# A change to a kernel

A Trainium2 kernel in raw Bass. Each change is traced through the code before it is run; then its result is given, and at the end why.

## The inputs

From the reference program:

~~~python
kernel_name = 'mk_decoder_postln_d1_seqx_r8_5469e0'
~~~

The reference program's inputs, by name, type and shape:

~~~text
x: float32 [16, 64, 512]
ctx_4096: float32 [16, 64, 512]
L0_attn_Wq: float32 [512, 512]
L0_attn_Wk: float32 [512, 128]
L0_attn_Wv: float32 [512, 128]
L0_attn_Wo: float32 [512, 512]
L0_xattn_Wq: float32 [512, 64]
L0_xattn_Wkv: float32 [1024, 64]
L0_xattn_Wout: float32 [64, 512]
L0_xattn_b_out: float32 [64]
L0_xattn_g: float32 [1, 64, 1]
L0_ffn_gate_w: float32 [16, 512]
L0_ffn_bias: float32 [16]
L0_ffn_Wg: float32 [16, 256, 512]
L0_ffn_Wu: float32 [16, 256, 512]
L0_ffn_Wd: float32 [16, 512, 256]
L0_ffn_Sg: float32 [256, 512]
L0_ffn_Su: float32 [256, 512]
L0_ffn_Sd: float32 [512, 256]
~~~

## The kernel

This version passes the check below. Parts that the changes do not touch are left out, as marked.

~~~python
from contextlib import ExitStack
import concourse.bass as bass
import concourse.mybir as mybir
import numpy as np
F32, F16, BF16, U32 = mybir.dt.float32, mybir.dt.float16, mybir.dt.bfloat16, mybir.dt.uint32
ALU = mybir.AluOpType
ACT = mybir.ActivationFunctionType
AX = mybir.AxisListType
B, S, H = 16, 64, 512
PAIRS = B // 2
HC = H // 128
NHQ, NHKV, D = 32, 8, 16
# ... lines 13 to 15 left out
E, TOPK, I = 16, 4, 256
EPS = 1e-5
WS = 64.0
NEG = -1e30
LANES, SUBS = 96, 2
BLOCK = LANES * SUBS
BLOCKS = -(-((B * S * TOPK + E * (BLOCK - 1)) // BLOCK) // 2) * 2
TILES = SUBS * BLOCKS
LEAST = -(-B * S * TOPK // (2 * BLOCK))
SEL_STEP, PAIRS_STEP, ROWS_STEP, TABLES_STEP = 9, 23, 27, 36
WEXP = 2 * I * HC + H * I // 128
# ... lines 27 to 30 left out
def decoder_layer(nc, d):
    ctx = ExitStack()
    with ctx:
        def sb(name, shape, dt=F32):
            return ctx.enter_context(nc.sbuf_tensor(name, shape, dt))
        pairs_stack = ExitStack()
        def sb_pairs(name, shape, dt=F32):
            return pairs_stack.enter_context(nc.sbuf_tensor(name, shape, dt))
        def sem(name):
            return ctx.enter_context(nc.semaphore(name))
# ... lines 41 to 43 left out
        xres = sb("xres", [128, PAIRS, H])
# ... lines 45 to 48 left out
        before = sb("before", [128, E, E])
# ... lines 50 to 104 left out
        qsum = sb_pairs("qsum", [128, 8, XH])
        qrec = sb_pairs("qrec", [128, 8, XH])
        q_e = sb_pairs("q_e", [128, 2, H])
# ... lines 108 to 114 stand in the diff
        osq = sb_pairs("osq", [128, H])
        ort = sb_pairs("ort", [128, H])
        y2 = sb_pairs("y2", [128, H])
        st2 = sb_pairs("st2", [128, 6])
        mv2 = sb_pairs("mv2", [128, 2])
        ln2 = sb_pairs("ln2", [128, 1])
        rstd2 = sb_pairs("rstd2", [128, 1])
# ... lines 122 to 128 stand in the diff
        px = ctx.enter_context(nc.psum_tensor("px", [128, 1024], F32))
        pgu = pk[:].rearrange("p (i c) -> p i c", i=2)
        py = px[:].rearrange("p (i c) -> p i c", i=2)
        pzt = pf[:, 0:256]
        s_const, s_wraw, s_wqkv, s_wh, s_wl = (sem(n) for n in ("s_const", "s_wraw", "s_wqkv", "s_wh", "s_wl"))
        s_setv, s_setp, s_seta = sem("s_setv"), sem("s_setp"), sem("s_seta")
        s_ld_xt, s_ld_x, s_ld_c, s_ld_ct = (sem(n) for n in ("s_ld_xt", "s_ld_x", "s_ld_c", "s_ld_ct"))
        s_xh, s_xl, s_qkv, s_rope, s_vbd = (sem(n) for n in ("s_xh", "s_xl", "s_qkv", "s_rope", "s_vbd"))
        s_qkt, s_qts, s_kbd, s_sc = (sem(n) for n in ("s_qkt", "s_qts", "s_kbd", "s_sc"))
        s_amax, s_asub, s_aexp, s_asum, s_arec = (sem(n) for n in ("s_amax", "s_asub", "s_aexp", "s_asum", "s_arec"))
        s_anorm, s_pt, s_pts, s_pv, s_ot, s_wo = (sem(n) for n in ("s_anorm", "s_pt", "s_pts", "s_pv", "s_ot", "s_wo"))
        s_ln1, s_rs1 = sem("s_ln1"), sem("s_rs1")
        s_ch, s_cl, s_x1h, s_x1l = (sem(n) for n in ("s_ch", "s_cl", "s_x1h", "s_x1l"))
        s_kmm, s_kmax, s_kexp, s_ktr, s_kts = (sem(n) for n in ("s_kmm", "s_kmax", "s_kexp", "s_ktr", "s_kts"))
        s_kx, s_kxs, s_m, s_krec, s_mts = (sem(n) for n in ("s_kx", "s_kxs", "s_m", "s_krec", "s_mts"))
        s_qmm, s_qmax, s_qsub, s_qexp, s_qsum, s_qrec = (sem(n) for n in ("s_qmm", "s_qmax", "s_qsub", "s_qexp", "s_qsum", "s_qrec"))
        s_qnorm, s_qtr, s_xq = (sem(n) for n in ("s_qnorm", "s_qtr", "s_xq"))
        s_fin, s_oc, s_osq, s_var, s_vln, s_rst = (sem(n) for n in ("s_fin", "s_oc", "s_osq", "s_var", "s_vln", "s_rst"))
# ... lines 147 to 158 stand in the diff
            iteration(1, True, True, True)
            with eng.Fori(2, PAIRS - 1) as j:
                iteration(j, True, True, True)
# ... lines 162 to 176 left out
        with nc.Block() as block:
            @block.sync
            def _(sp):
                def load_xt(j):
                    if due(j):
                        sp.wait_ge(s_xl, j)
                    sp.dma_start(xt_st[:], d["xt"][bass.ds(j, 1)].rearrange("o p c t -> (o p) c t")).then_inc(s_ld_xt, 16)
                def load_x(j):
                    if due(4 * j - 3):
                        sp.wait_ge(s_ln1, 4 * j - 3)
                    sp.dma_start(x_st[:], d["x"][bass.ds(j, 1)].rearrange("o p h -> (o p) h")).then_inc(s_ld_x, 16)
# ... lines 188 to 202 left out
                def store_x2(j):
                    sp.wait_ge(s_x2st, j + 1)
                    if due(16 * j):
                        sp.wait_ge(s_x2w, 16 * j)
                    sp.dma_start(x2_rows[bass.ds(128 * j, 128)], xres[:, bass.ds(j, 1), :].rearrange("p o h -> p (o h)")).then_inc(s_x2w, 16)
                sp.dma_start(w_in[:], d["wqkv"]).then_inc(s_wqkv, 16)
                load_xt(0)
                for name, tile in CONSTS:
                    sp.dma_start(tile[:], d[name]).then_inc(s_const, 16)
                for name, tile in RAW:
                    sp.dma_start(tile[:], d[name]).then_inc(s_wraw, 16)
                load_c(0)
                load_x(0)
                load_xt(1)
                iteration(0, 1)
                iteration(1, 1)
# ... lines 219 to 226 stand in the diff
                store_x2(PAIRS - 3)
# ... lines 228 to 234 stand in the diff
                    pe.wait_ge(s_xh, j + 1)
                    pe.wait_ge(s_xl, j + 1)
# ... lines 237 to 441 left out
            def _(act):
# ... lines 443 to 551 left out
                def score_out(j):
                    act.wait_ge(s_gate, j + 1)
                    act.activation(score[:, bass.ds(j, 1), :].rearrange("p o e -> p (o e)"), pf[:, 0:E], ACT.Copy,
                                   scale=-1 / WS).then_inc(s_score, 1)
# ... lines 556 to 633 left out
            def _(dve):
# ... lines 635 to 731 left out
                def norm2(j):
# ... lines 733 to 735 left out
                    dve.tensor_scalar(x2_st[:], y2[:], mv2[:, 0:1], rstd2[:], ALU.subtract, ALU.mult).then_inc(s_ln2, 1)
                def x2t_lo(j):
                    dve.wait_ge(s_xfh, j + 1)
                    dve.tensor_tensor(xf_l[:, bass.ds(j, 1)].rearrange("p o c t -> p (o c t)"), pf[:],
                                      xf_h[:, bass.ds(j, 1)].rearrange("p o c t -> p (o c t)"), ALU.subtract).then_inc(s_xfl, 1)
                def setup():
                    dve.wait_ge(s_const, 16 * len(CONSTS))
                    dve.tensor_copy(mask_q[:], mask_q_in).then_inc(s_setv, 1)
                    dve.tensor_copy(mask_k[:], mask_k_in).then_inc(s_setv, 1)
                    dve.wait_ge(s_wraw, 16 * len(RAW))
                    dve.tensor_reduce(bmean[:], xvec[:, 2:2 + XD], AX.X, ALU.add).then_inc(s_setv, 1)
                    dve.wait_ge(s_seta, SETA)
                    for raw, hi, lo in ((xw_in[:, 0, :], xwq_h[:], xwq_l[:]), (gw_in[:], gw_h[:], gw_l[:])):
                        dve.scalar_tensor_tensor(lo, raw, WS, hi, ALU.mult, ALU.subtract).then_inc(s_setv, 1)
                    dve.scalar_tensor_tensor(xwk_l[:], xw_in[:, 1, :], -1.0, xwk_h[:], ALU.mult, ALU.subtract).then_inc(s_setv, 1)
                def setup_values():
# ... lines 752 to 760 stand in the diff
                                          pmean[rows, :].unsqueeze(2).to_broadcast([64, XH, XD]), ALU.subtract).then_inc(s_setv, 1)
                def attention(j):
# ... lines 763 to 766 left out
                    dve.wait_ge(s_setv, SETM)
# ... lines 768 to 773 left out
                def iteration(j, attend, keys, prev):
                    for u in range(8):
# ... lines 776 to 806 left out
                            if u == 5:
                                a_total(j + 1, 1)
# ... lines 809 to 815 stand in the diff
                    dve.wait_ge(s_wh, c // 2 + 1)
                    dve.scalar_tensor_tensor(wqkv_l[:, c:c + 2, :], w_in[:, c:c + 2, :], WS, wqkv_h[:, c:c + 2, :],
                                             ALU.mult, ALU.subtract).then_inc(s_wl, 1)
                walk(dve, attention, iteration)
            @block.gpsimd
            def _(pool):
                def a_norm(j, b):
                    pool.wait_ge(s_arec, 2 * j + b + 1)
                    pool.tensor_tensor(prob[:, b], prob[:, b], arec[:, b, :].unsqueeze(2).to_broadcast([128, 16, S]),
                                       ALU.mult).then_inc(s_anorm, 1)
                def q_norm(j, u):
                    pool.wait_ge(s_qrec, 8 * j + u + 1)
                    q = q_e[:, u % 2, :].rearrange("p (h d) -> p h d", d=XD)
                    pool.tensor_tensor(q, q, qrec[:, u, :].unsqueeze(2).to_broadcast([128, XH, XD]),
                                       ALU.mult).then_inc(s_qnorm, 1)
                def keep_x2(j):
                    pool.wait_ge(s_ln2, 4 * j + 4)
                    pool.wait_ge(s_x2t, j + 1)
                    pool.tensor_copy(xres[:, bass.ds(j, 1), :].rearrange("p o h -> p (o h)"), x2_st[:]).then_inc(s_x2st, 1)
# ... lines 835 to 911 left out
        rstd3 = sb("rstd3", [128, PAIRS, 1])
        y3 = sb("y3", [128, 4, H])
        GUC = 2 * I * HC
        gu_raw = sb("gu_raw", [128, 2, GUC])
        dn_raw = sb("dn_raw", [128, 2, WEXP - GUC])
        sh_h = sb("sh_h", [128, WEXP], F16)
        sh_l = sb("sh_l", [128, WEXP], F16)
        tri = sb("tri", [128, 128], F16)
        count = sb("count", [128, 128])
        token = sb("token", [128, PAIRS])
# ... lines 922 to 935 left out
        wk = sb("wk", [128, PAIRS, TOPK])
        place = sb("place", [128, PAIRS, E])
# ... lines 938 to 954 stand in the diff
        ysb = sb("ysb", [128, 2 * SUBS, H])
        bg = sb("bg", [128, 2, BLOCK])
# ... lines 957 to 963 stand in the diff
        s_xt, s_gxh, s_gxl, s_guh, s_gul, s_dnh, s_dnl, s_stage, s_yo, s_add = (
            sem(n) for n in ("s_xt", "s_gxh", "s_gxl", "s_guh", "s_gul", "s_dnh", "s_dnl", "s_stage", "s_yo", "s_add"))
# ... lines 966 to 976 stand in the diff
        GU = [pk[:, 0:512], pk[:, 512:1024], px[:, 0:512], px[:, 512:1024]]
# ... lines 978 to 989 stand in the diff
                def load_gu(b, s):
                    e = sp.value_load(owner_i[0:1, bass.ds(b, 1)], min_val=0, max_val=E - 1)
                    sp.dma_start(gu_raw[:, s], d["wgu"][bass.ds(e * 128, 128)]).then_inc(s_ldgu[s], 16)
# ... lines 993 to 1002 stand in the diff
                            sp.wait_ge(s_gul, 4 * p + 2 * h + 4)
                            sp.sem_inc(s_passed_sp, 1)
                            load_gu(2 * p + h + 3, 1 - h)
                        if not last:
# ... lines 1007 to 1031 stand in the diff
                for sent in s_out:
                    sp.wait_ge(sent, 16 * (PAIRS // 4))
            @block.tensor
            def _(pe):
                def shared(tiles):
                    first, behind = tiles[0], tiles[-1] + 1
                    for i in range(first, behind + 2):
# ... lines 1039 to 1053 left out
                        if i >= first + 2:
                            pe.wait_ge(h_zl, i - 1)
                            if i >= 4:
                                pe.wait_ge(s_acc, i - 3)
                            for n, (x, w) in enumerate(((z_h, sh_h), (z_h, sh_l), (z_l, sh_h))):
                                for c in range(2):
# ... lines 1060 to 1066 stand in the diff
                    pe.matmul(pa[:, 16 * k:128], ones[:], sel[:, 0:PAIRS - k, :].rearrange("p i e -> p (i e)"),
                              start=False, stop=(k == PAIRS - 1))
                for k in range(PAIRS):
                    mm = pe.matmul(pa[:, 512:512 + E], ones[:], sel[:, k, :], start=(k == 0), stop=(k == PAIRS - 1))
                mm.then_inc(s_pos, 1)
                pe.wait_ge(s_shl, 3)
                shared(EARLY)
                for k in range(PAIRS * TOPK):
                    if k % (PAIRS * TOPK // 2) == 0:
# ... lines 1076 to 1082 stand in the diff
                    q = SUBS * h + sub
                    for c in range(HC):
                        mm = pe.transpose(XT[q % 2][:, LANES * c:LANES * c + LANES], xg[0:LANES, q, 128 * c:128 * c + 128],
                                          ident[0:LANES, 0:LANES])
                    mm.then_inc(s_xt, 1)
# ... lines 1088 to 1103 left out
                def pair(p, first, last):
                    for h in range(2):
                        pe.wait_ge(s_gxl, 2 * SUBS * p + SUBS * h + SUBS)
                        pe.wait_ge(s_gul, 4 * p + 2 * h + 2)
                        if not (first and h == 0):
                            pe.wait_ge(s_z, 2 * p + h)
                        gate_up(h)
                        for sub in range(SUBS):
                            if not (last and h == 1):
                                if h == 0:
                                    pe.wait_ge(s_ldx[SUBS + sub], 16 * p + 16)
                                else:
                                    pe.wait_ge(s_ldx[sub], 16 * p + 32)
                                pe.wait_ge(s_gxl, 2 * SUBS * p + SUBS * h + SUBS + sub - 1)
                                turn_x(1 - h, sub)
                        for sub in range(SUBS):
                            if not (first and h == 0):
                                if sub == 0:
                                    pe.wait_ge(s_zl, 2 * p + h)
                                    pe.wait_ge(s_dnl, 2 * p + h)
                                if not (first and h == 1 and sub < 2):
                                    pe.wait_ge(s_yo, 2 * SUBS * p + SUBS * h - SUBS + sub - 1)
                                project(1 - h, sub)
# ... lines 1127 to 1143 left out
                pe.wait_ge(s_yo, 2 * SUBS * n)
                shared(LATE)
            @block.scalar
            def _(act):
                act.wait_ge(s_route, 2)
                act.activation(score[:], score[:], ACT.Exp).then_inc(s_sco, 1)
                act.wait_ge(s_ldsh, 16)
                for lo, hi in SHARED:
                    act.activation(sh_h[:, lo:hi], sh_raw[:, lo:hi], ACT.Copy, scale=WS).then_inc(s_shh, 1)
                def shared(tiles):
                    first, behind = tiles[0], tiles[-1] + 1
                    for i in range(first, behind + 1):
                        if i < behind:
# ... lines 1157 to 1159 left out
                            act.activation(sg[:, i % 2, :], pgu[:, i % 2, 0:I], ACT.Silu, scale=1 / WS).then_inc(h_sg, 1)
                        if i > first:
                            act.wait_ge(h_zt, i)
                            if i >= 3:
                                act.wait_ge(h_y, i - 2)
                            act.activation(z_h[:, (i - 1) % 2].rearrange("p c t -> p (c t)"), pzt[:], ACT.Copy).then_inc(h_zh, 1)
# ... lines 1166 to 1173 stand in the diff
                def split_dn(s):
                    act.activation(w_h[:, s, GUC:WEXP], dn_raw[:, s], ACT.Copy, scale=WS).then_inc(s_dnh, 1)
                def split_x(h, sub):
                    act.activation(xg_h[:, h, :, LANES * sub:LANES * sub + LANES],
                                   XT[(SUBS * h + sub) % 2][:, 0:HC * LANES].rearrange("p (c t) -> p c t", c=HC), ACT.Copy).then_inc(s_gxh, 1)
                def out(h, sub):
                    q = SUBS * h + sub
                    act.activation(ysb[0:LANES, q], YB[q % 2][0:LANES], ACT.Copy, scale=1 / (WS * ZS)).then_inc(s_yo, 1)
                def pair(p, first, second, last):
                    for h in range(2):
                        if not (last and h == 1):
                            if h == 0:
                                act.wait_ge(s_ldgu[1], 16 * p + 16)
                            else:
                                act.wait_ge(s_ldgu[0], 16 * p + 32)
                            if not (first and h == 0):
                                act.wait_ge(s_gu, 4 * p + 2 * h)
                            split_gu(1 - h, 0)
                            split_gu(1 - h, 1)
                        act.wait_ge(s_lddn[h], 16 * p + 16)
                        if not first:
                            act.wait_ge(s_y, 2 * SUBS * p + SUBS * h - SUBS)
                        split_dn(h)
                        act.wait_ge(s_gu, 4 * p + 2 * h + 1)
                        if not (first and h == 0):
                            act.wait_ge(s_z, 2 * p + h)
                        act.activation(bg[:], gate_t, ACT.Silu, scale=1 / WS).then_inc(s_sg, 1)
                        if not (last and h == 1):
                            for sub in range(SUBS):
                                act.wait_ge(s_xt, 2 * SUBS * p + SUBS * h + SUBS + sub + 1)
                                split_x(1 - h, sub)
                        act.wait_ge(s_z, 2 * p + h + 1)
                        act.activation(bz_h[:, h], bz[:], ACT.Copy).then_inc(s_zh, 1)
                        if not (first and h == 0):
                            for sub in range(SUBS):
                                act.wait_ge(s_y, 2 * SUBS * p + SUBS * h - SUBS + sub + 1)
                                if h == 1 and not first:
                                    act.wait_ge(s_sty[sub], 16 * p)
                                if h == 0 and not second:
                                    act.wait_ge(s_sty[SUBS + sub], 16 * p - 16)
                                out(1 - h, sub)
                act.wait_ge(s_route, PAIRS_STEP)
# ... lines 1216 to 1221 left out
                for sub in range(SUBS):
                    act.wait_ge(s_xt, sub + 1)
# ... lines 1224 to 1228 left out
                pair(n - 1, False, False, True)
                for sub in range(SUBS):
                    act.wait_ge(s_y, 2 * SUBS * n - SUBS + sub + 1)
                    act.wait_ge(s_sty[SUBS + sub], 16 * n - 16)
                    out(1, sub)
# ... lines 1234 to 1254 stand in the diff
                def step(ins):
                    nonlocal steps
                    ins.then_inc(s_route, 1)
                    steps += 1
                    dve.wait_ge(s_route, steps)
                choices = [128, PAIRS, TOPK, E]
                def route(part):
                    if part == 0:
# ... lines 1263 to 1269 left out
                        for i in range(PAIRS):
                            dve.wait_ge(s_max, i + 1)
# ... lines 1272 to 1278 stand in the diff
                        step(dve.tensor_tensor(sel[:], pick[:, :, 0, :], pick[:, :, 1, :], ALU.add))
                        assert steps == SEL_STEP
                    if part == 1:
                        step(dve.tensor_reduce(total[:], top[:, :, 0:TOPK], AX.X, ALU.add))
# ... lines 1283 to 1302 left out
                        assert steps == ROWS_STEP
                    if part == 2:
                        step(dve.scalar_tensor_tensor(place[:], begin[:].unsqueeze(1).to_broadcast([128, PAIRS, E]), float(BLOCK),
                                                      pa[:, 0:128].rearrange("p (i e) -> p i e", e=E), ALU.mult, ALU.add))
# ... lines 1307 to 1313 stand in the diff
                        step(dve.scalar_tensor_tensor(lane[:], tile_in[:], -float(LANES), slot[:], ALU.mult, ALU.add))
                    if part == 4:
                        n = PAIRS * TOPK
                        dve.tensor_tensor(at_tile[:], count_h[:, 0:TILES].unsqueeze(1).to_broadcast([128, n, TILES]),
                                          tile_in[:].rearrange("p i k -> p (i k)").unsqueeze(2).to_broadcast([128, n, TILES]),
                                          ALU.is_equal).then_inc(s_put, 1)
                    if part == 5:
                        for half in range(2):
                            a, b = PAIRS // 2 * half, PAIRS // 2 * (half + 1)
                            m = PAIRS // 2 * TOPK
                            dve.tensor_tensor(at_lane[:, TOPK * a:TOPK * b], count_h[:, 0:LANES].unsqueeze(1).to_broadcast([128, m, LANES]),
                                              lane[:, a:b].rearrange("p i k -> p (i k)").unsqueeze(2).to_broadcast([128, m, LANES]),
                                              ALU.is_equal).then_inc(s_put, 1)
                step(dve.memset(ones[:], 1.0))
                route(0)
                for c, (lo, hi) in enumerate(SHARED):
                    dve.wait_ge(s_shh, c + 1)
                    dve.scalar_tensor_tensor(sh_l[:, lo:hi], sh_raw[:, lo:hi], WS, sh_h[:, lo:hi],
                                             ALU.mult, ALU.subtract).then_inc(s_shl, 1)
                def shared(i, first, behind):
                    if i < behind:
# ... lines 1335 to 1337 left out
                        dve.scalar_tensor_tensor(z[:, i % 2, :], pgu[:, i % 2, I:2 * I], ZS / WS, sg[:, i % 2, :],
                                                 ALU.mult, ALU.mult).then_inc(h_z, 1)
# ... lines 1340 to 1343 left out
                    if i >= first + 2:
                        dve.wait_ge(h_y, i - 1)
                        dve.scalar_tensor_tensor(xres[:, i - 2, :], py[:, i % 2, :], 1 / (WS * ZS), xres[:, i - 2, :],
                                                 ALU.mult, ALU.add).then_inc(s_acc, 1)
                route(1)
                for part in range(len(EARLY) + 2):
                    shared(part, 0, len(EARLY))
                    if part < 3:
                        route(2 + part)
# ... lines 1353 to 1361 stand in the diff
                                             ALU.mult, ALU.subtract).then_inc(s_gul, 1)
                def split_x(h, sub):
                    hi = xg_h[:, h, :, LANES * sub:LANES * sub + LANES]
# ... lines 1365 to 1373 stand in the diff
                        dve.wait_ge(s_dnh, 2 * p + h + 1)
                        dve.scalar_tensor_tensor(w_l[:, h, GUC:WEXP], dn_raw[:, h], WS, w_h[:, h, GUC:WEXP],
                                                 ALU.mult, ALU.subtract).then_inc(s_dnl, 1)
                        dve.wait_ge(s_sg, 2 * p + h + 1)
                        dve.wait_ge(s_gu, 4 * p + 2 * h + 2)
# ... lines 1379 to 1388 stand in the diff
                for piece in range(2):
                    dve.wait_ge(s_guh, piece + 1)
                    split_gu(0, piece)
# ... lines 1392 to 1460 stand in the diff
    cx = i["ctx_4096"].reshape(PAIRS, 128, H)
    wq = i["L0_attn_Wq"].reshape(H, NHKV, REP, D).transpose(0, 2, 1, 3).reshape(H, H)
    wo = i["L0_attn_Wo"].reshape(NHKV, REP, D, H).transpose(1, 0, 2, 3).reshape(REP, 128, H)
    wqkv = np.concatenate([wq, i["L0_attn_Wk"], i["L0_attn_Wv"]], 1)
# ... lines 1465 to 1475 left out
    wg, wu, wd = (np.concatenate([i["L0_ffn_S" + n][None], i["L0_ffn_W" + n]], 0) for n in "gud")
    gu = np.stack([wg, wu], 1).transpose(0, 3, 1, 2).reshape(E + 1, HC, 128, 2 * I).transpose(0, 2, 1, 3)
    down = wd.transpose(0, 2, 1).reshape(E + 1, I // 128, 128, H).transpose(0, 2, 1, 3)
    gu, down = gu.reshape(E + 1, 128, -1), down.reshape(E + 1, 128, -1)
# ... lines 1480 to 1487 stand in the diff
        "wqkv": c(wqkv.reshape(HC, 128, 768).transpose(1, 0, 2)), "wo": c(wo.transpose(1, 0, 2)),
        "xw": c(np.stack([dup(i["L0_xattn_Wq"].T), dup(xwkv[:H].T)], 1)),
        "wv": c(xwkv[H:].reshape(XH, XD, XD).transpose(1, 0, 2)),
        "wout": c(i["L0_xattn_Wout"].T.reshape(XH, XD, XD).transpose(1, 0, 2)),
# ... lines 1492 to 1509 left out
~~~

## The check

Each version is built for the chip and then run in the instruction-level simulator with its race detector on. The run must end, and the outputs must be finite and agree with the reference within bounds. A version can fail by a data race, a semaphore race, a deadlock, NaN or inf, wrong values, a read of memory that it has not written, or a refusal by the build. The simulator fills memory that was never written with NaN and refuses most reads of bytes that still belong to an earlier tile.

## Change 1, to the kernel above

~~~diff
--- before.py
+++ after.py
@@ -108,7 +108,6 @@
         x_q = sb_pairs("x_q", [128, 2, 4, H])
         mask_q_in = prob[:].rearrange("p b g m -> p (b g m)")[:, 0:128]
         mask_k_in = prob[:, 1, 0:NHKV, :]
-        zero = sb_pairs("zero", [128, H])
         w_in = k_t[:].rearrange("p b t c -> p (b t c)")[:, 0:HC * 768].rearrange("p (c n) -> p c n", c=HC)
         xw_in = x_q[:].rearrange("p b t c -> p (b t c)")[:, 0:2 * H].rearrange("p (c n) -> p c n", c=2)
         oc = sb_pairs("oc", [128, H])
@@ -122,7 +121,7 @@
         x2_st = sb_pairs("x2_st", [128, H])
         sh_raw = sh_raw_t[:]
         x2_rows = nc.dram_tensor("x2_rows", (B * S, H), F32, kind="Internal").ap()
-        y_rows = nc.dram_tensor("y_rows", (TILES * LANES, H), F32, kind="Internal").ap()
+        y_rows = nc.dram_tensor("y_rows", (B * S * TOPK, H), F32, kind="Internal").ap()
         pa = ctx.enter_context(nc.psum_tensor("pa", [128, 1536], F32))
         pf = ctx.enter_context(nc.psum_tensor("pf", [128, 512], F32))
         pk = ctx.enter_context(nc.psum_tensor("pk", [128, 1024], F32))
@@ -147,12 +146,12 @@
         s_ln2, s_rs2, s_x2st, s_x2t, s_xfh, s_xfl, s_gate, s_score = (
             sem(n) for n in ("s_ln2", "s_rs2", "s_x2st", "s_x2t", "s_xfh", "s_xfl", "s_gate", "s_score"))
         s_y2 = sem("s_y2")
-        s_zero, s_ldsh, s_x2w = sem("s_zero"), sem("s_ldsh"), sem("s_x2w")
+        s_ldsh, s_x2w = sem("s_ldsh"), sem("s_x2w")
         s_out = [sem(f"s_out{i}") for i in range(4)]
         s_route, s_gu, s_sg, s_z, s_zh, s_zl, s_y, s_acc = (
             sem(n) for n in ("s_route", "s_gu", "s_sg", "s_z", "s_zh", "s_zl", "s_y", "s_acc"))
         s_stat3, s_rs3, s_norm3 = sem("s_stat3"), sem("s_rs3"), sem("s_norm3")
-        SETA, SETV, SETM = 3, 15, 10
+        SETA, SETV, SETM = 3, 14, 9
         def walk(eng, attention, iteration):
             attention(0)
             iteration(0, True, True, False)
@@ -219,8 +218,6 @@
                 with sp.Fori(2, PAIRS - 2) as j:
                     iteration(j, 1)
                     store_x2(j - 2)
-                sp.dma_start(y_rows[2 * BLOCK * LEAST:].rearrange("(t p) h -> p t h", p=LANES),
-                             zero[0:LANES].unsqueeze(1).to_broadcast([LANES, TILES - 2 * SUBS * LEAST, H])).then_inc(s_zero, 16)
                 iteration(PAIRS - 2, 2)
                 store_x2(PAIRS - 4)
                 iteration(PAIRS - 1, 3)
@@ -228,7 +225,6 @@
                 sp.dma_start(sh_raw, d["wsh"]).then_inc(s_ldsh, 16)
                 store_x2(PAIRS - 2)
                 store_x2(PAIRS - 1)
-                sp.wait_ge(s_zero, 16)
             @block.tensor
             def _(pe):
                 def qkv(j):
@@ -752,9 +748,9 @@
                     dve.wait_ge(s_setp, 1)
                     dve.tensor_reduce(pmean[:], pf[:].rearrange("p (h o) -> p h o", o=XD), AX.X, ALU.add).then_inc(s_setv, 1)
                     dve.scalar_tensor_tensor(bc[:], bmean[:], -1 / XD, xvec[:, 0:1], ALU.mult, ALU.add).then_inc(s_setv, 1)
-                    dve.wait_ge(s_setv, 11)
+                    dve.wait_ge(s_setv, 10)
                     dve.tensor_scalar(pmean[:], pmean[:], 1 / XD, None, ALU.mult).then_inc(s_setv, 1)
-                    dve.wait_ge(s_setv, 13)
+                    dve.wait_ge(s_setv, 12)
                     for b in range(2):
                         rows = slice(64 * b, 64 * b + 64)
                         dve.tensor_tensor(pbd[rows, :, b, :], pf[rows, :].rearrange("p (h o) -> p h o", o=XD),
@@ -809,7 +805,6 @@
                         if prev and u == 5:
                             norm2_stats(j - 1)
                 dve.memset(vbd[:], 0.0).then_inc(s_setv, 1)
-                dve.memset(zero[:], 0.0).then_inc(s_setv, 1)
                 dve.memset(pbd[:], 0.0).then_inc(s_setv, 1)
                 dve.memset(eps[:], EPS).then_inc(s_setv, 1)
                 for c in range(0, HC, 2):
@@ -938,17 +933,21 @@
         slot = sb("slot", [128, PAIRS, TOPK])
         tile_in = sb("tile_in", [128, PAIRS, TOPK])
         lane = sb("lane", [128, PAIRS, TOPK])
-        slot_i = sb("slot_i", [128, PAIRS * TOPK], U32)
+        vacant = sb("vacant", [128, TILES])
+        order = sb("order", [128, TOPK])
         at_lane = sb("at_lane", [128, PAIRS * TOPK, LANES], F16)
         at_tile = sb("at_tile", [128, PAIRS * TOPK, TILES], F16)
+        at_pair = sb("at_pair", [128, PAIRS * TOPK, 2, TILES], F16)
         neg = sb("neg", [128, PAIRS, 1])
         owner = sb("owner", [128, BLOCKS, E])
         earlier = sb("earlier", [128, E, E])
         row_f = sb("row_f", [128, BLOCKS])
         ids = sb("ids", [128, TILES], U32)
+        ids_y = sb("ids_y", [128, TILES], U32)
         owner_f = sb("owner_f", [128, BLOCKS])
         owner_i = sb("owner_i", [128, BLOCKS], mybir.dt.int32)
         at_x = sb("at_x", [128, 2 * SUBS], U32)
+        at_y = sb("at_y", [128, 2 * SUBS], U32)
         xg = sb("xg", [128, 2 * SUBS, H])
         xg_h = sb("xg_h", [128, 2, HC, BLOCK], F16)
         xg_l = sb("xg_l", [128, 2, HC, BLOCK], F16)
@@ -957,7 +956,7 @@
         bz = sb("bz", [128, 2, BLOCK])
         bz_h = sb("bz_h", [128, 2, 2, BLOCK], F16)
         bz_l = sb("bz_l", [128, 2, 2, BLOCK], F16)
-        yg = sb("yg", [128, 8, H])
+        y_at = sb("y_at", [128, 3, TOPK * H])
         s_tab, s_sco, s_shh, s_shl, s_pos, s_ids = (
             sem(n) for n in ("s_tab", "s_sco", "s_shh", "s_shl", "s_pos", "s_ids"))
         h_gu, h_sg, h_z, h_zt, h_zh, h_zl, h_y = (sem(n) for n in ("h_gu", "h_sg", "h_z", "h_zt", "h_zh", "h_zl", "h_y"))
@@ -966,11 +965,12 @@
         s_ldgu, s_lddn = ([sem(f"{n}{i}") for i in range(2)] for n in ("s_ldgu", "s_lddn"))
         s_ldx, s_sty = ([sem(f"{n}{i}") for i in range(2 * SUBS)] for n in ("s_ldx", "s_sty"))
         s_neg = sem("s_neg")
+        s_xz, s_stage_y, s_kth, s_sent = sem("s_xz"), sem("s_stage_y"), sem("s_kth"), sem("s_sent")
         s_max, s_put, s_put_act = (sem(n) for n in ("s_max", "s_put", "s_put_act"))
         s_passed, s_passed_sp = sem("s_passed"), sem("s_passed_sp")
         s_yg = [sem(f"s_yg{i}") for i in range(8)]
         EARLY, LATE = range(0, PAIRS // 2), range(PAIRS // 2, PAIRS)
-        LATE_SLOTS = ((4, 5, 6), (7,), (8,), (9,))
+        LATE_SLOTS = ((4, 5, 6, 7), (8, 9), (), ())
         SHARED = [(1024 * c, 1024 * (c + 1)) for c in range(3)]
         PIECES = [(0, GUC // 2), (GUC // 2, GUC)]
         XT = [pa[:, 0:512], pa[:, 512:1024]]
@@ -978,12 +978,14 @@
         gate_t = pk[:].rearrange("p (i c) -> p i c", i=2)[:, :, 0:BLOCK]
         up_t = px[:].rearrange("p (i c) -> p i c", i=2)[:, :, 0:BLOCK]
         YB = [pf[:], pa[:, 1024:1536]]
+        YT = [gu_raw[:, 0], gu_raw[:, 1], dn_raw[:].rearrange("p s c -> p (s c)"), xg[:].rearrange("p q h -> p (q h)")]
+        YT += [ysb[:].rearrange("p q h -> p (q h)")] + [y_at[:, i] for i in range(3)]
         def pairs_of_blocks(eng):
             return eng.value_load(pairs_i[0:1, 0:1], min_val=0, max_val=BLOCKS // 2 - LEAST) + LEAST
         with nc.Block() as block:
             @block.sync
             def _(sp):
-                for name, tile in (("tri", tri), ("count", count), ("token", token)):
+                for name, tile in (("tri", tri), ("count", count), ("token", token), ("order", order)):
                     sp.dma_start(tile[:], d[name]).then_inc(s_tab, 16)
                 sp.wait_ge(s_route, ROWS_STEP)
                 n = pairs_of_blocks(sp)
@@ -993,10 +995,7 @@
                 def load_dn(b, s):
                     e = sp.value_load(owner_i[0:1, bass.ds(b, 1)], min_val=0, max_val=E - 1)
                     sp.dma_start(dn_raw[:, s], d["wdn"][bass.ds(e * 128, 128)]).then_inc(s_lddn[s], 16)
-                def store(p, q):
-                    sp.wait_ge(s_yo, 2 * SUBS * p + q + 1)
-                    sp.dma_start(y_rows[bass.ds(2 * BLOCK * p + LANES * q, LANES)], ysb[0:LANES, q]).then_inc(s_sty[q], 16)
-                def pair(p, first, behind):
+                def pair(p, behind):
                     last = behind == 1
                     for h in range(2):
                         if not (last or behind == 2 and h == 1):
@@ -1007,25 +1006,20 @@
                             sp.wait_ge(s_dnl, 2 * p + h + 1)
                             sp.sem_inc(s_passed_sp, 1)
                             load_dn(2 * p + h + 2, h)
-                        if h == 0 and not first:
-                            for q in (SUBS, SUBS + 1):
-                                store(p - 1, q)
-                        if h == 1:
-                            for q in (0, 1):
-                                store(p, q)
                 load_gu(0, 0)
                 load_dn(0, 0)
                 load_gu(1, 1)
                 load_dn(1, 1)
                 sp.wait_ge(s_gul, 2)
                 load_gu(2, 0)
-                pair(0, True, 0)
-                with sp.Fori(1, n - 2) as p:
-                    pair(p, False, 0)
-                pair(n - 2, False, 2)
-                pair(n - 1, False, 1)
-                for q in (SUBS, SUBS + 1):
-                    store(n - 1, q)
+                with sp.Fori(0, n - 2) as p:
+                    pair(p, 0)
+                pair(n - 2, 2)
+                pair(n - 1, 1)
+                for sent in s_sty:
+                    sp.wait_ge(sent, 16 * n)
+                for t in range(PAIRS):
+                    sp.dma_start(YT[t], y_rows[128 * TOPK * t:128 * TOPK * (t + 1)].rearrange("(p k) h -> p (k h)", k=TOPK)).then_inc(s_yg[t], 16)
                 for i in range(PAIRS):
                     sp.wait_ge(s_norm3, i + 1)
                     sp.dma_start(d["out"][i], y3[:, i % 4]).then_inc(s_out[i % 4], 16)
@@ -1060,7 +1054,7 @@
                                     mm = pe.matmul(py[:, i % 2, :], x[:, i % 2, c, :], w[:, 2048 + 512 * c:2560 + 512 * c],
                                                    start=(n == 0 and c == 0), stop=(n == 2 and c == 1))
                             mm.then_inc(h_y, 1)
-                pe.wait_ge(s_tab, 48)
+                pe.wait_ge(s_tab, 64)
                 pe.wait_ge(s_route, SEL_STEP)
                 pe.matmul(pa[:, 0:128], tri[:], sel[:].rearrange("p i e -> p (i e)"), start=True, stop=False)
                 for k in range(1, PAIRS):
@@ -1076,7 +1070,9 @@
                         pe.wait_ge(s_put, 2 + k // (PAIRS * TOPK // 2))
                     if k % TOPK == 0:
                         pe.wait_ge(s_put_act, k // TOPK + 1)
-                    mm = pe.matmul(pa[0:LANES, 1024:1024 + TILES], at_lane[:, k, :], at_tile[:, k, :],
+                    if k == 0:
+                        pe.wait_ge(s_kth, PAIRS)
+                    mm = pe.matmul(pa[0:LANES, 1024:1024 + 2 * TILES], at_lane[:, k, :], at_pair[:, k].rearrange("p i t -> p (i t)"),
                                    start=(k == 0), stop=(k == PAIRS * TOPK - 1))
                 mm.then_inc(s_ids, 1)
                 def turn_x(h, sub):
@@ -1166,8 +1162,8 @@
                 shared(EARLY)
                 act.wait_ge(s_put, 1)
                 for i in range(PAIRS):
-                    part = at_tile[:, TOPK * i:TOPK * i + TOPK].rearrange("p k t -> p (k t)")
-                    act.activation(part, part, ACT.Copy, scale=token[:, i:i + 1]).then_inc(s_put_act, 1)
+                    act.activation(at_pair[:, TOPK * i:TOPK * i + TOPK, 0, :], at_tile[:, TOPK * i:TOPK * i + TOPK], ACT.Copy,
+                                   scale=token[:, i:i + 1]).then_inc(s_put_act, 1)
                 def split_gu(s, piece):
                     lo, hi = PIECES[piece]
                     act.activation(w_h[:, s, lo:hi], gu_raw[:, s, lo:hi], ACT.Copy, scale=WS).then_inc(s_guh, 1)
@@ -1234,21 +1230,20 @@
                 shared(LATE)
                 act.preload_act_table_set("natural_log_exp_and_others")
                 def roots3(t):
-                    act.wait_ge(s_stat3, t // 2 * 4 + 3 + t % 2)
+                    act.wait_ge(s_stat3, 2 * t + 2)
                     act.activation(ln3[:, t, :], mv3[:, t, 1:2], ACT.Ln, bias=eps[:]).then_inc(s_rs3, 1)
                     act.wait_ge(s_rs3, 2 * t + 1)
                     act.activation(rstd3[:, t, :], ln3[:, t, :], ACT.Exp, scale=-0.5).then_inc(s_rs3, 1)
-                for t in range(4):
+                def norm3(t):
+                    act.wait_ge(s_neg, t + 1)
+                    if t >= 4:
+                        act.wait_ge(s_out[t % 4], 16)
+                    act.activation(y3[:, t % 4], xres[:, t, :], ACT.Identity, bias=neg[:, t], scale=rstd3[:, t, :]).then_inc(s_norm3, 1)
+                for t in range(PAIRS):
                     roots3(t)
-                for i in range(PAIRS // 2):
-                    for t in (2 * i, 2 * i + 1):
-                        if i >= 2:
-                            roots3(t)
-                    for t in (2 * i, 2 * i + 1):
-                        act.wait_ge(s_neg, t + 1)
-                        if t >= 4:
-                            act.wait_ge(s_out[t % 4], 16)
-                        act.activation(y3[:, t % 4], xres[:, t, :], ACT.Identity, bias=neg[:, t], scale=rstd3[:, t, :]).then_inc(s_norm3, 1)
+                    if t >= 1:
+                        norm3(t - 1)
+                norm3(PAIRS - 1)
             @block.vector
             def _(dve):
                 steps = 0
@@ -1272,7 +1267,7 @@
                             dve.max_index(top_e[:, i], top[:, i], sig[:, i]).then_inc(s_max, 1)
                         dve.wait_ge(s_max, 2 * PAIRS)
                         step(dve.tensor_copy(top_f[:], top_e[:]))
-                        dve.wait_ge(s_tab, 48)
+                        dve.wait_ge(s_tab, 64)
                         step(dve.tensor_tensor(mask[:], top_f[:, :, 0:TOPK].unsqueeze(3).to_broadcast(choices),
                                                count[:, 0:E].unsqueeze(1).unsqueeze(2).to_broadcast(choices), ALU.is_equal))
                         step(dve.tensor_tensor(pick[:, :, 0:2, :], mask[:, :, 0:2, :], mask[:, :, 2:4, :], ALU.add))
@@ -1307,7 +1302,6 @@
                         step(dve.tensor_tensor(pick[:], mask[:], place[:].unsqueeze(2).to_broadcast(choices), ALU.mult))
                         step(dve.tensor_reduce(slot[:], pick[:], AX.X, ALU.add))
                     if part == 3:
-                        step(dve.tensor_scalar(slot_i[:].rearrange("p (i k) -> p i k", k=TOPK), slot[:], 0.0, None, ALU.add))
                         step(dve.tensor_scalar(tile_in[:], slot[:], 1.0 / LANES, 0.5 / LANES - 0.5, ALU.mult, ALU.add))
                         step(dve.tensor_scalar(tile_in[:], tile_in[:], ROUND, None, ALU.add))
                         step(dve.tensor_scalar(tile_in[:], tile_in[:], -ROUND, None, ALU.add))
@@ -1353,9 +1347,13 @@
                     if part == 4:
                         route(5)
                 dve.wait_ge(s_ids, 1)
-                assert steps == TABLES_STEP - 1
-                step(dve.tensor_copy(ids[0:LANES], pa[0:LANES, 1024:1024 + TILES]))
+                assert steps == TABLES_STEP - 2
+                step(dve.tensor_scalar(vacant[0:LANES], pa[0:LANES, 1024:1024 + TILES], 0.0, 2.0 * B * S, ALU.is_equal, ALU.mult))
+                step(dve.scalar_tensor_tensor(ids[0:LANES], pa[0:LANES, 1024:1024 + TILES], -1.0, vacant[0:LANES], ALU.add, ALU.add))
                 assert steps == TABLES_STEP
+                dve.tensor_copy(at_x[0:LANES], ids[0:LANES, 0:2 * SUBS]).then_inc(s_stage, 1)
+                step(dve.scalar_tensor_tensor(ids_y[0:LANES], ids[0:LANES], float(TOPK), pa[0:LANES, 1024 + TILES:1024 + 2 * TILES],
+                                              ALU.mult, ALU.add))
                 def split_gu(s, piece):
                     lo, hi = PIECES[piece]
                     dve.scalar_tensor_tensor(w_l[:, s, lo:hi], gu_raw[:, s, lo:hi], WS, w_h[:, s, lo:hi],
@@ -1365,9 +1363,18 @@
                     dve.tensor_tensor(xg_l[:, h, :, LANES * sub:LANES * sub + LANES],
                                       XT[(SUBS * h + sub) % 2][:, 0:HC * LANES].rearrange("p (c t) -> p c t", c=HC),
                                       hi, ALU.subtract).then_inc(s_gxl, 1)
-                def pair(p, first, last):
+                def stage_x(h, b):
+                    dve.tensor_copy(at_x[0:LANES, SUBS * h:SUBS * h + SUBS], ids[0:LANES, bass.ds(SUBS * b, SUBS)]).then_inc(s_stage, 1)
+                def stage_y(h, b):
+                    dve.tensor_copy(at_y[0:LANES, SUBS * h:SUBS * h + SUBS], ids_y[0:LANES, bass.ds(SUBS * b, SUBS)]).then_inc(s_stage_y, 1)
+                def pair(p, first, second, last):
                     for h in range(2):
-                        if not (last and h == 1):
+                        b = 2 * p + h
+                        if not (first and h == 0):
+                            if not first and not (second and h == 0):
+                                dve.wait_ge(s_sent, SUBS * b - 2 * SUBS)
+                            stage_y(1 - h, b - 1)
+                        if not (last == 2 and h == 1):
                             for piece in range(2):
                                 dve.wait_ge(s_guh, 4 * p + 2 * h + piece + 3)
                                 split_gu(1 - h, piece)
@@ -1379,10 +1386,12 @@
                         if not (first and h == 0):
                             dve.wait_ge(s_zl, 2 * p + h)
                         dve.scalar_tensor_tensor(bz[:], up_t, ZS / WS, bg[:], ALU.mult, ALU.mult).then_inc(s_z, 1)
-                        if not (last and h == 1):
+                        if not (last == 2 and h == 1):
                             for sub in range(SUBS):
                                 dve.wait_ge(s_gxh, 2 * SUBS * p + SUBS * h + SUBS + sub + 1)
                                 split_x(1 - h, sub)
+                            if not (last == 2 or last == 1 and h == 1):
+                                stage_x(1 - h, b + 3)
                         dve.wait_ge(s_zh, 2 * p + h + 1)
                         dve.tensor_tensor(bz_l[:, h], bz[:], bz_h[:, h], ALU.subtract).then_inc(s_zl, 1)
                 n = pairs_of_blocks(dve)
@@ -1392,69 +1401,92 @@
                 for sub in range(SUBS):
                     dve.wait_ge(s_gxh, sub + 1)
                     split_x(0, sub)
-                pair(0, True, False)
-                with dve.Fori(1, n - 1) as p:
-                    pair(p, False, False)
-                pair(n - 1, False, True)
+                stage_x(0, 2)
+                pair(0, True, False, 0)
+                pair(1, False, True, 0)
+                with dve.Fori(2, n - 2) as p:
+                    pair(p, False, False, 0)
+                pair(n - 2, False, False, 1)
+                pair(n - 1, False, False, 2)
+                dve.wait_ge(s_sent, 2 * SUBS * n - 2 * SUBS)
+                stage_y(1, 2 * n - 1)
                 def centre3(t):
                     dve.wait_ge(s_rs3, 2 * t + 2)
                     dve.tensor_scalar(neg[:, t], mv3[:, t, 0:1], rstd3[:, t, :], -1.0, ALU.mult, ALU.mult).then_inc(s_neg, 1)
                 for i in range(PAIRS // 2):
                     for late in LATE_SLOTS[i]:
                         shared(late, len(EARLY), PAIRS)
-                    if i == 2:
-                        for t in range(4):
-                            centre3(t)
+                    for t in (2 * i, 2 * i + 1):
+                        dve.wait_ge(s_yg[t], 16)
+                        dve.wait_ge(s_acc, t + 1)
                     for k in range(TOPK):
-                        if i == 3 and k == 2:
-                            centre3(4)
-                            centre3(5)
                         for t in (2 * i, 2 * i + 1):
                             m = 8 * i + 2 * k + t % 2
-                            dve.wait_ge(s_yg[m % 8], 16 * i + 16)
-                            if k == 0:
-                                dve.wait_ge(s_acc, t + 1)
-                            else:
+                            if k:
                                 dve.wait_ge(s_add, m - 1)
-                            dve.scalar_tensor_tensor(xres[:, t, :], yg[:, m % 8], wk[:, t, k:k + 1], xres[:, t, :],
+                            dve.scalar_tensor_tensor(xres[:, t, :], YT[t][:, H * k:H * k + H], wk[:, t, k:k + 1], xres[:, t, :],
                                                      ALU.mult, ALU.add).then_inc(s_add, 1)
                     for t in (2 * i, 2 * i + 1):
                         dve.wait_ge(s_add, 8 * i + 7 + t % 2)
                         dve.bn_stats(st3[:, t, :], xres[:, t, :]).then_inc(s_stat3, 1)
-                    for t in (2 * i, 2 * i + 1):
-                        dve.wait_ge(s_stat3, 4 * i + 1 + t % 2)
+                        dve.wait_ge(s_stat3, 2 * t + 1)
                         dve.bn_aggr(mv3[:, t, :], st3[:, t, :]).then_inc(s_stat3, 1)
-                centre3(6)
-                centre3(7)
+                    if i:
+                        centre3(2 * i - 2)
+                        centre3(2 * i - 1)
+                centre3(PAIRS - 2)
+                centre3(PAIRS - 1)
             @block.gpsimd
             def _(pool):
-                def load_x(t, q, count):
-                    pool.tensor_copy(at_x[0:LANES, q:q + 1], ids[0:LANES, bass.ds(t, 1)]).then_inc(s_stage, 1)
-                    pool.wait_ge(s_stage, count + 1)
+                def load_x(q):
+                    pool.indirect_dma_start(xg[0:LANES, q], None, x2_rows,
+                                            bass.IndirectOffsetOnAxis(ap=at_x[0:LANES, q:q + 1], axis=0),
+                                            bounds_check=B * S - 1, oob_is_err=False).then_inc(s_ldx[q], 16)
+                def put_y(b, h, sub):
+                    q = SUBS * h + sub
+                    pool.wait_ge(s_yo, SUBS * b + sub + 1)
                     pool.sem_inc(s_passed, 1)
-                    pool.indirect_dma_start(xg[0:LANES, q], None, x2_rows,
-                                            bass.IndirectOffsetOnAxis(ap=at_x[0:LANES, q:q + 1], axis=0)).then_inc(s_ldx[q], 16)
+                    pool.indirect_dma_start(y_rows, bass.IndirectOffsetOnAxis(ap=at_y[0:LANES, q:q + 1], axis=0),
+                                            ysb[0:LANES, q], None, bounds_check=B * S * TOPK - 1, oob_is_err=False,
+                                            engine_sem=s_sent).then_inc(s_sty[q], 16)
+                def pair(p, first, last):
+                    for h in range(2):
+                        b = 2 * p + h
+                        if not (last == 2 or last == 1 and h == 1):
+                            pool.wait_ge(s_xt, SUBS * b + 2 * SUBS)
+                            pool.wait_ge(s_stage, b + 3)
+                            pool.sem_inc(s_passed, 1)
+                            for sub in range(SUBS):
+                                load_x(SUBS * (1 - h) + sub)
+                        if not (first and h == 0):
+                            pool.wait_ge(s_stage_y, b)
+                            for sub in range(SUBS):
+                                put_y(b - 1, 1 - h, sub)
+                pool.memset(xg[:], 0.0).then_inc(s_xz, 1)
+                pool.wait_ge(s_put, 1)
+                for i in range(PAIRS):
+                    pool.tensor_tensor(at_pair[:, TOPK * i:TOPK * i + TOPK, 1, :], at_tile[:, TOPK * i:TOPK * i + TOPK],
+                                       order[:].unsqueeze(2).to_broadcast([128, TOPK, TILES]), ALU.mult).then_inc(s_kth, 1)
+                pool.wait_ge(s_xz, 1)
                 pool.wait_ge(s_x2w, 16 * PAIRS)
-                pool.wait_ge(s_route, TABLES_STEP)
-                for t in range(2 * SUBS):
-                    load_x(t, t, t)
+                pool.wait_ge(s_stage, 1)
+                pool.sem_inc(s_passed, 1)
+                for q in range(2 * SUBS):
+                    load_x(q)
+                pool.wait_ge(s_xt, SUBS)
+                pool.wait_ge(s_stage, 2)
+                pool.sem_inc(s_passed, 1)
+                for sub in range(SUBS):
+                    load_x(sub)
                 n = pairs_of_blocks(pool)
-                with pool.Fori(0, n - 1) as p:
-                    for h in range(2):
-                        pool.wait_ge(s_xt, 2 * SUBS * p + SUBS * h + SUBS)
-                        pool.sem_inc(s_passed, 1)
-                        for sub in range(SUBS):
-                            t = 2 * SUBS * p + SUBS * h + 2 * SUBS + sub
-                            load_x(t, SUBS * h + sub, t)
-                for sent in s_sty:
-                    pool.wait_ge(sent, 16 * n)
-                    pool.sem_inc(s_passed, 1)
-                for m in range(PAIRS * TOPK):
-                    c = TOPK * (m // 8 * 2 + m % 2) + m % 8 // 2
-                    if m >= 8:
-                        pool.wait_ge(s_add, m - 7)
-                    pool.indirect_dma_start(yg[:, m % 8], None, y_rows,
-                                            bass.IndirectOffsetOnAxis(ap=slot_i[:, c:c + 1], axis=0)).then_inc(s_yg[m % 8], 16)
+                pair(0, True, 0)
+                with pool.Fori(1, n - 2) as p:
+                    pair(p, False, 0)
+                pair(n - 2, False, 1)
+                pair(n - 1, False, 2)
+                pool.wait_ge(s_stage_y, 2 * n)
+                for sub in range(SUBS):
+                    put_y(2 * n - 1, 1, sub)
 def layouts(i):
     c = np.ascontiguousarray
     x = i["x"].reshape(PAIRS, 128, H)
@@ -1480,8 +1512,9 @@
     return {
         "wgu": c(gu[1:].reshape(E * 128, -1)), "wdn": c(down[1:].reshape(E * 128, -1)), "wsh": c(np.concatenate([gu[0], down[0]], 1)),
         "tri": np.triu(np.ones((128, 128), np.float16), 1),
+        "order": c(np.broadcast_to(np.arange(TOPK, dtype=np.float32), (128, TOPK))),
         "count": c(np.broadcast_to(np.arange(128, dtype=np.float32), (128, 128))),
-        "token": c(np.arange(B * S, dtype=np.float32).reshape(PAIRS, 128).T),
+        "token": c(np.arange(1, B * S + 1, dtype=np.float32).reshape(PAIRS, 128).T),
         "before": c(np.broadcast_to(np.tril(np.ones((E, E), np.float32), -1), (128, E, E))),
         "x": c(x), "xt": c(x.reshape(PAIRS, 128, HC, 128).transpose(0, 3, 2, 1)),
         "ctx": c(cx), "ctxt": c(cx.reshape(PAIRS, 128, 4, 128).transpose(0, 3, 2, 1)),
~~~

### Trace

1. The hunks, in the diff's order.
   - `zero`, its memset, its store and `s_zero` go. `SETV, SETM` become 14 and 9, and two `s_setv` waits drop by one.
   - `y_rows` becomes 4096 rows, indexed by token and choice.
   - New SBUF: `vacant`, `order`, `at_pair`, `ids_y`, `at_y`, `y_at`. `slot_i` and `yg` go.
   - New semaphores: `s_xz, s_stage_y, s_kth, s_sent`. `LATE_SLOTS` changes and `YT` names eight views.
   - SP loses its stores and gains eight dense loads.
   - PE waits for `s_tab` 64 and `s_kth`, and its id matmul doubles in width.
   - ACT writes `at_pair` plane 0, and its tail is reordered.
   - DVE builds `ids`, `ids_y`, `at_x`, `at_y`, and has a new tail.
   - Pool zeroes `xg`, writes `at_pair` plane 1, gathers and scatters with bounds.
   - The host gives `order`, and `token` starts at 1.

2. Is the `s_setv` numbering right? Increments in order: vbd 1, pbd 2, eps 3, the masks 4 and 5, bmean 6, the two in the loop 7 and 8, `xwk_l` 9. That is SETM. Then pmean 10, bc 11, the scaled pmean 12, two pbd blocks 13 and 14. `dve.wait_ge(s_setv, 10)` covers the pmean reduce, 12 covers the scaling and 14 is SETV. The removed `sp.wait_ge(s_zero, 16)` guarded only the `zero` store.

3. Sizes. BLOCK = 192; (4096 + 3056)//192 = 37, so BLOCKS = 38, TILES = 76, LEAST = 11. n runs from 11 to 19. The id matmul writes `pa[0:LANES, 1024:1024 + 2 * TILES]`, 152 fp32 columns inside one 512-column bank.

4. Who writes `at_pair` before PE reads it? ACT writes plane 0 after `s_put` 1, and PE waits `s_put_act` k//4+1. Pool writes plane 1, and PE waits `s_kth` 8 at k = 0. Pool never waits `s_tab` for `order`; however DVE waits `s_tab` 64 in `route(0)` before the `at_tile` write that raises `s_put`, so the order carries over. The planes are disjoint bytes, and neither engine now overwrites `at_tile`. Token 1024 and products up to 3 are exact in fp16.

5. Index values. An occupied slot gives token+1, so `ids` = token and `ids_y` = 4·token + k. A vacant slot gives 0, so `vacant` = 2048, `ids` = 2047, `ids_y` = 8188. Both exceed the bounds 1023 and 4095 and are skipped with `oob_is_err=False`. Each DVE operation has one PSUM input, and `step` waits between them. One step was removed, so 34 = `TABLES_STEP - 2` before and 36 after the two new ones.

6. Could a skipped gather row leave NaN in `xg`? `pool.memset(xg[:], 0.0)` covers all of it and `s_xz` is waited before the first gather. Later vacant rows keep older finite rows, and their scatter is skipped. All 4096 (token, k) pairs own one slot each, so every row of `y_rows` is written before the dense loads.

7. Gather loop. `s_stage` is 1 after the first copy, 2 after `stage_x(0, 2)`, and b+3 after block b's stage. Pool at b waits `s_stage` b+3 and `s_xt` 2b+4, so block b+1 has left `xg`, and it loads block b+3 into half 1-h. For b = 0 that is block 3 in q 2, 3; for p = n-2, h = 0 it is block 2n-1; after that both sides skip. The overwrite of `at_x` follows `s_gxh` of block b+1, hence its completed gather. PE's `s_ldx` thresholds of 16p+16 and 16p+32 still match.

8. Scatter loop. DVE at b stages block b-1 in `at_y` half 1-h. Its last user was block b-3, and blocks 0..b-3 give `s_sent` 2b-4, the value waited. At b = 1 and 2 there is no earlier user; at b = 3 the wait is 2; at the end it is 4n-4. Pool waits `s_stage_y` b, then `s_yo` 2(b-1)+sub+1. For `ysb`, ACT waits `s_sty` 16p or 16p-16, which names block two back.

9. Is there a cycle through `s_sent`? DVE at b needs the put of b-3, done in Pool's trip b-2. That trip needs `s_xt` through block b-1, `s_stage` b+1, `s_stage_y` b-2 and ACT's `out` of block b-3. All come from DVE trips no later than b-2. No cycle forms.

10. `s_sent` counts through `engine_sem`, while data completion is `s_sty`. The Trainium skill says a pair of Q7 cores generates the SWDGE descriptors, so a signal from the issuing engine can mark the indices as consumed. Its exact meaning is not printed. Scatters in flight write disjoint rows; whether the race detector goes by real rows or by the whole of `y_rows` is not printed either.

11. Tail loads. SP waits all four `s_sty` at 16n; each q has exactly n puts. The Trainium skill says the full increment means the data has landed, so the `y_rows` reads are ordered. `gu_raw`, `dn_raw`, `xg` and `ysb` were last read ahead of the final `s_yo`, through PE and ACT. The view sizes are 2048 floats each: 2048, 2·1024, 4·512 and TOPK·H. There are eight views.

12. DVE tail. The late slots 4–7 then 8, 9 give `s_acc` 6 after the first trip and 8 after the second; the waits t+1 reach 2, 4, 6, 8. `s_add` m-1 covers the earlier addition to the same tile. `s_stat3` is 2t+1 after stats and 2t+2 after aggregation, the value ACT waits for.

13. ACT tail order: roots 0, roots 1, norm 0, roots 2, norm 1. Norm 0 needs `centre3(0)`, which DVE reaches in trip 1 after `s_rs3` 2. `centre3(3)` needs 8, from roots 3, which follows norm 1 and `s_neg` 2. At the end `centre3(7)` needs roots 7 after norm 5, whose `s_neg` 6 came in trip 3. No cycle.

14. Space. Growth is about 9.5 KiB for `at_pair` and 24 KiB for `y_at`, less 16 KiB for `yg`, about 18 KiB net. The total cannot be formed, since many allocations are left out.

15. Weighing. No fault follows from the printed lines. The riskiest access is DVE's rewrite of `at_y` during the scatter, closed by `dve.wait_ge(s_sent, SUBS * b - 2 * SUBS)`. Remaining doubts are the space total and the detector's view of overlapping scatters. The forecast is a pass.

Verdict before the run: it passes the check (chance of passing: 70 in 100).

### Result

The version failed with a data race.

~~~text
RaceCondition: Single-core race (core 0)
WRITE(at_y) without proper synchronization with prior op READ(at_y) that updates s_sty0 to 16, but this WRITE only waited on s_sty0 >= 0.
Prior Instruction I-5523 :  PL DMACopy out=[dt.float32@y_rows_set:[[512, 4096], [1, 512]]] in=[dt.float32@ysb_set:[[2048, 96], [1, 512]], dt.uint32@at_y_set:[[4, 96], [1, 1]], R[Pool_val_4095_5521]] queue=qPoolDynamic mode=Copy oob_is_err=False cce_op=AluOpType.bypass single_packet=False ant_dge_precooked=False  update:S[s_sty0]+=16 update:S[s_sent]++1
Current Instruction I-5020 : DVE TensorCopy wait:S[s_sent]>=2 out=[dt.uint32@at_y_set:[[4, 96], [1, 2]]] in=[dt.uint32@ids_y_set+4:[[76, 96], [1, 2]]]  update:S[s_stage_y]++1
~~~

## Trying a fix

The `DVE TensorCopy` that writes `at_y` waited only for `s_sent>=2`, while the first `put_y` scatter still counts as reading `at_y` until `s_sty0` reaches 16. The source offset `ids_y_set+4` is block 2, so this is `stage_y(0, 2)` at b = 3, reusing the half of block 0. The change set the fault off with `dve.wait_ge(s_sent, SUBS * b - 2 * SUBS)`: `engine_sem=s_sent` does not order the DMA's completed read, which steps 8 and 15 assumed. A repair has to wait for completion of both scatters of block b-3. In slots `SUBS * (1 - h) + sub` their count is 16p-16 for h = 0 and 16p for h = 1. The final `stage_y(1, 2 * n - 1)` has the same slip and needs 16n-16. Waiting in DVE leaves Pool free to issue further scatters.

~~~diff
--- before.py
+++ after.py
@@ -966,5 +966,5 @@
         s_ldx, s_sty = ([sem(f"{n}{i}") for i in range(2 * SUBS)] for n in ("s_ldx", "s_sty"))
         s_neg = sem("s_neg")
-        s_xz, s_stage_y, s_kth, s_sent = sem("s_xz"), sem("s_stage_y"), sem("s_kth"), sem("s_sent")
+        s_xz, s_stage_y, s_kth = sem("s_xz"), sem("s_stage_y"), sem("s_kth")
         s_max, s_put, s_put_act = (sem(n) for n in ("s_max", "s_put", "s_put_act"))
         s_passed, s_passed_sp = sem("s_passed"), sem("s_passed_sp")
@@ -1373,5 +1373,6 @@
                         if not (first and h == 0):
                             if not first and not (second and h == 0):
-                                dve.wait_ge(s_sent, SUBS * b - 2 * SUBS)
+                                for sub in range(SUBS):
+                                    dve.wait_ge(s_sty[SUBS * (1 - h) + sub], 16 * p + 16 * h - 16)
                             stage_y(1 - h, b - 1)
                         if not (last == 2 and h == 1):
@@ -1409,5 +1410,6 @@
                 pair(n - 2, False, False, 1)
                 pair(n - 1, False, False, 2)
-                dve.wait_ge(s_sent, 2 * SUBS * n - 2 * SUBS)
+                for sub in range(SUBS):
+                    dve.wait_ge(s_sty[SUBS + sub], 16 * n - 16)
                 stage_y(1, 2 * n - 1)
                 def centre3(t):
@@ -1448,6 +1450,6 @@
                     pool.sem_inc(s_passed, 1)
                     pool.indirect_dma_start(y_rows, bass.IndirectOffsetOnAxis(ap=at_y[0:LANES, q:q + 1], axis=0),
-                                            ysb[0:LANES, q], None, bounds_check=B * S * TOPK - 1, oob_is_err=False,
-                                            engine_sem=s_sent).then_inc(s_sty[q], 16)
+                                            ysb[0:LANES, q], None, bounds_check=B * S * TOPK - 1,
+                                            oob_is_err=False).then_inc(s_sty[q], 16)
                 def pair(p, first, last):
                     for h in range(2):
~~~

DVE now waits for the full completion counts of the scatters that last read each half of `at_y`. The next increment of the same `s_sty` slot follows `s_stage_y`, hence follows the wait, so no semaphore race arises. The awaited put belongs to block b-3, so no cycle forms, and no memory is added. The two scatters of block 0 were issued before the failing write without a report on `y_rows`. Later loop trips and the tail loads could still hide a fault. Chance of passing: 80 in 100.

The patched version passed the check.

The pass confirms that waiting for the scatters' completion before `at_y` is rewritten satisfies the check. The patched version was not run on a chip. The patch removes the race that the check reports; no run shows whether a chip would have met it. It gives up the release by `s_sent`: DVE holds its trip's splits until block b-3's data has landed. The tail wait was mended with the loop's, and no run tested either alone.

## Why change 1 failed

The deciding rule comes from the message: for the check, an index tile stays in use by the scatter until the semaphore of the DMA itself has its full count. A count given through `engine_sem` does not end that use there.

Nothing protected these lines before the change, because `at_y` is new. SP stored `ysb` densely without indices, and `slot_i` was written once.

Harm to a chip is unclear. The Trainium skill's DMA page has Q7 cores compute the SWDGE descriptors and says that only the full 16 means that all data landed. Neither run shows when `engine_sem` counts relative to the index read.

The trace in hindsight. Step 10 reached the right place and let it go. It noted that `s_sent` counts through `engine_sem` "while data completion is `s_sty`" and that "Its exact meaning is not printed". Step 15 then named the `s_sent` wait as what closes the `at_y` rewrite, and left the meaning of `engine_sem` out of its remaining doubts. The unsupported inference is step 10's "a signal from the issuing engine can mark the indices as consumed": that Q7 cores generate the descriptors does not say that the index read has ended when `s_sent` counts.

Step 8's arithmetic is right: blocks 0 to b-3 do give 2b-4. What it lacked was a reason why that count ends the scatter's read of its indices.

Step 11 is false in one part: the last read of `ysb` is Pool's final scatter, and `put_y` issues it after its wait for the final `s_yo`, so it does not come ahead of the final `s_yo`. The load into `ysb` is still ordered, because SP first waits for all four `s_sty` at 16n.

The printed code showed the doubt. One instruction carries both `engine_sem=s_sent` and `.then_inc(s_sty[q], 16)`, and the DMA's own completion is the latter. ACT takes `s_sty` before reusing `ysb`, a source of the same scatter; DVE used a different semaphore for `at_y`, the other source.

Step 10's second doubt, overlapping scatters into `y_rows`, did not matter to the check: the patched version still issues a block's two scatters with no completion wait between them, and it passed.

To carry over. When a change reuses an index tile of an indirect DMA, check that the overwrite is ordered after the full count of that DMA's own completion semaphore, by a wait of its own engine or through another engine that has waited for it. The new write to `at_x` is ordered the second way: PE waits for `s_ldx`, and DVE follows through `s_gxh`. An `engine_sem` count whose meaning is unproven does not give that order.
